# A change to a kernel

A Trainium2 kernel in raw Bass. Each change is traced through the code before it is run; then its result is given, and at the end why.

## The inputs

From the reference program:

~~~python
kernel_name = 'mk_adaln_ffn_d1_seqx_r2_4e4282'
~~~

The reference program's inputs, by name, type and shape:

~~~text
x: float32 [8, 512, 512]
cond_256: float32 [8, 128]
L0_cond_q_right: float32 [4, 128]
L0_cond_spectral_gate: float32 [1, 1, 1, 128]
L0_ffn_gate_w: float32 [8, 512]
L0_ffn_w1: float32 [8, 512, 512]
L0_ffn_w2: float32 [8, 512, 512]
~~~

## The kernel

This version passes the check below. Parts that the changes do not touch are left out, as marked.

~~~python
import numpy as np
from contextlib import ExitStack
import concourse.bass as bass
from concourse import mybir
FP32 = mybir.dt.float32
F32R = mybir.dt.float32r
FP16 = mybir.dt.float16
U32 = mybir.dt.uint32
I32 = mybir.dt.int32
ALU = mybir.AluOpType
ACT = mybir.ActivationFunctionType
AX = mybir.AxisListType
P = 128
B, T_SEQ, D = 8, 512, 512
N = B * T_SEQ
NT = N // P
E, F = 8, 512
CAP = N // E
C4 = D // P
F4 = F // P
S4 = CAP // P
LAST = E - 1
TG = 512
NG = N // TG
TPG = TG // P
CHUNKS = ((0, 8), (8, 16), (16, 24), (24, 32))
GW = 32
XRING = 4
KV, KA = 4, 3
KT = KV + KA
ROUNDS = 7
TC = P // E
NR = NT + 1
ZW = 3 * E
UNASSIGNED = 16.0
SPARE = CAP
EARLY = 7 * N // 8
NEPS = 1e-8
THRESHOLD = 0.9
KEY_ULP = 2.0 ** -23
ABOVE = 2.0 ** -24 * (1 + 2.0 ** -20)
G8, G9 = 2.0 ** -8, 2.0 ** -9
WIDTH, WIDTH1 = 0.25, 0.125
BINS = ([(0.0, 0.0 - G9)] + [(31 * k * G8, 31 * k * G8 - G9) for k in range(1, 8)]
        + [(1.25, 1.5 - G9), (447 * G8, 447 * G8 - G9), (2.25, 682 * G8), (745 * G8, 745 * G8 - G9), (3.375, 3.75 - G9),
           (4.375, 1228 * G8), (5.375, 1493 * G8), (6.375, 1755 * G8), (7.375, 2015 * G8), (8.5, 8.5 - WIDTH)])
TL = len(BINS) - 1
SPLIT = 1.25
NL = TL * E
def table(*columns):
    spans, at = {}, 0
    for name, width in columns:
        spans[name] = (at, at + width)
        at += width
    return spans, at
CF, NCF = table(("ident", P))
CG, NCG = table(("sel", E), ("slot", S4), ("start", KT), ("need", KT), ("step", ROUNDS * KT), ("offset", ROUNDS * KT),
                ("tops", NL))
CA, NCA = table(("same", P), ("ones", P), ("levels", NL))
CH, NCH = table(("iota", CAP), ("chunks", P), ("lower", P), ("diff", P), ("shift", P), ("nwrap", P), ("wrap", P),
                ("rowbase", 2))
QA, QB, QG = 13, 29, 45
QS = QG + E * C4
NQ = QS + 32
SA = [[1, -1, -1, -1], [1, 1, -1, 1], [1, 1, 1, -1], [1, -1, 1, 1]]
SB = [[1, 1, 1, 1], [-1, 1, -1, 1], [-1, 1, 1, -1], [-1, -1, 1, 1]]
def build(nc, xt_d, x_d, small_d, w1_d, w2_d, cf_d, cg_d, ca_d, ch_d, out_d):
    probs_d = nc.dram_tensor("probs_scratch", (N * ZW, 1), FP32, kind="Internal").ap()
    ctx = ExitStack()
    with ctx:
        ctx.enter_context(nc.allow_low_precision(reason="counts up to 256 are exact in float16"))
        def sb(name, shape, dt=FP32):
            return ctx.enter_context(nc.sbuf_tensor(name, shape, dt))
        def sem(name):
            return ctx.enter_context(nc.semaphore(name))
        cf = sb("cf", [P, NCF])
        cg = sb("cg", [P, NCG])
        ca = sb("ca", [P, NCA], FP16)
        ch = sb("ch", [P, NCH], FP16)
        small = sb("small", [P, NQ])
        cfv = lambda k: cf[:, CF[k][0]:CF[k][1]]
        cgv = lambda k: cg[:, CG[k][0]:CG[k][1]]
        cav = lambda k: ca[:, CA[k][0]:CA[k][1]]
        chv = lambda k: ch[:, CH[k][0]:CH[k][1]]
        sq = sb("sq", [P, 12])
        nrm = sb("nrm", [P, 12])
        facA = sb("facA", [P, 4, 4])
        facB = sb("facB", [P, 4, 4])
        ham = sb("ham", [P, 4, 4, 4])
        rot = sb("rot", [P, 4, 4])
        gprod = sb("gprod", [P, C4, E, C4])
        gfold = sb("gfold", [P, C4, GW])
        region = sb("region", [P, XRING * C4 * TG])
        xt = region[:, :].rearrange("p (r c n) -> p r c n", r=XRING, c=C4)
        probs = sb("probs", [P, NT, ZW])
        key = sb("key", [P, NT, E])
        cent = sb("cent", [P, 2, TPG * 2, E])
        key16 = sb("key16", [P, TPG * 2, E], FP16)
        rmax = sb("rmax", [P, 2, TPG * 2])
        rsum = sb("rsum", [P, 2, TPG * 2])
        csum = sb("csum", [P, TPG * 2, E])
        left = sb("left", [P, TPG * 2, E])
        below = sb("below", [P, NL])
        top = sb("top", [P, 1])
        keys = sb("keys", [P, N // TC])
        hits = region[:, 0:KT * N // TC // 2].bitcast(FP16).rearrange("p (k n) -> p k n", k=KT)
        base = sb("base", [P, 2, KT])
        thr = sb("thr", [P, 2, KT])
        nxt = sb("nxt", [P, KT])
        cnt = sb("cnt", [P, 2, KT], FP16)
        passed = sb("passed", [P, KT])
        best = sb("best", [P, 1])
        edge = sb("edge", [P, 2])
        scale = sb("scale", [P, 3])
        tb = sb("tb", [P, E])
        mask = sb("mask", [P, E, 2, NT], FP16)
        seg = sb("seg", [P, E * 2 * NT], FP16)
        incl = sb("incl", [P, E, 2, NT], FP16)
        rows = sb("rows", [P, E, 2, NR], FP16)
        begin = sb("begin", [P, E, 2])
        after = [sb(f"after{i}", [P, 2, CAP], FP16) for i in range(2)]
        before_slot = sb("before_slot", [P, S4, NT], FP16)
        tabf = sb("tabf", [P, S4])
        tabg = sb("tabg", [P, S4])
        tabx = sb("tabx", [P, S4])
        scat = sb("scat", [P, E, S4], U32)
        gath = sb("gath", [P, E, S4], U32)
        pidx = sb("pidx", [P, E, S4], U32)
        w1raw = sb("w1raw", [P, 2, C4, F])
        w2raw = sb("w2raw", [P, F4, D])
        w1rot = sb("w1rot", [P, C4, F])
        w1h = [sb(f"w1h{i}", [P, C4, F], F32R) for i in range(2)]
        w1l = [sb(f"w1l{i}", [P, C4, F], F32R) for i in range(2)]
        w2h = [sb(f"w2h{i}", [P, F4, D], F32R) for i in range(2)]
        w2l = [sb(f"w2l{i}", [P, F4, D], F32R) for i in range(2)]
        xg = [sb("xg", [P, S4, D])[:, :, :], region[:, 0:S4 * D].rearrange("p (s d) -> p s d", s=S4)]
        xh = sb("xh", [P, C4, CAP], F32R)
        xl = sb("xl", [P, C4, CAP], F32R)
        hf = sb("hf", [P, 2, CAP])
        hh = sb("hh", [P, F4, CAP], F32R)
        hl = sb("hl", [P, F4, CAP], F32R)
        score = sb("score", [P, 2, S4])
        ysb = sb("ysb", [P, S4, D])
        warm = sb("warm", [P, 1])
        ahead = xg[0][:, 0, :].bitcast(FP16)[:, 0:2 * TPG * 2 * E * (E - 1)].rearrange("p (b t e k) -> p b t e k", b=2, e=E, k=E - 1)
        mass = xg[0][:, 1, 0:TPG * 2 * E * (E - 1)].rearrange("p (t e k) -> p t e k", e=E, k=E - 1)
        lev = [sb("lev", [P, TPG * 2, NL], FP16)[:, :, :],
               xg[0][:, 2:4, :].rearrange("p s d -> p (s d)").bitcast(FP16)[:, 0:TPG * 2 * NL].rearrange("p (t l) -> p t l", l=NL)]
        parts = hf[:, :, 0:P]
        diag = ysb[:, :, :].rearrange("p s d -> p (s d)").rearrange("p (q c) -> p q c", c=P)
        bank = [ctx.enter_context(nc.psum_tensor(f"bank{i}", [P, 512], FP32)) for i in range(8)]
# ... lines 152 to 154 left out
        pbank, lbank, rbank, nbank = bank[1:3], [bank[0], bank[3]], bank[4:6], bank[7]
        fbank, kbank, cbank, obank, dbank = [bank[i] for i in (0, 3, 4, 5)], bank[6], bank[1:3], bank[3], bank[7]
        HALF = CAP // 2
        halved = lambda a, n: a[:, 2 * (n % 2):2 * (n % 2) + 2, HALF * (n // 2):HALF * (n // 2 + 1)]
        tiled = lambda a, e, n: halved(a, n) if e == 0 else a[:, n, :]
        paired = lambda a, e: a.rearrange("p (f n) -> p f n", f=2) if e == 0 else a
        starts_of = lambda n, e0, e1: (obank[:, 0:2 * (e1 - e0)] if n == 0 else
# ... lines 162 to 175 left out
        thr_ready, cnt_v, cnt_a, cnt_mm = sem("thr_ready"), sem("cnt_v"), sem("cnt_a"), sem("cnt_mm")
# ... lines 177 to 190 left out
        def _(sp):
            sp.dma_start(small[:, :], small_d).then_inc(small_in, 16)
            def load_x(g):
                if g >= XRING:
                    sp.wait_ge(parts_mm, g - XRING + 1)
                sp.dma_start(xt[:, g % XRING], xt_d[g]).then_inc(xt_in[g % XRING], 16)
            def load_w1(e):
                if e >= 2:
                    sp.wait_ge(w1_rot, C4 * (e - 1))
                sp.dma_start(w1raw[:, e % 2], w1_d[e]).then_inc(w1_in[e % 2], 16)
            def load_w2(e):
                if e >= 1:
                    sp.wait_ge(w2_lo, e)
                if e == 1:
                    sp.wait_ge(xt_mm, S4)
                sp.dma_start(w2raw[:, :, :], w2_d[e]).then_inc(w2_in, 16)
# ... lines 207 to 210 left out
            for g in range(2, NG):
                load_x(g)
            sp.dma_start(cg[:, :], cg_d).then_inc(cg_in, 16)
            sp.dma_start(ch[:, :], ch_d).then_inc(ch_in, 16)
            load_w1(0)
# ... lines 216 to 231 left out
        def _(pool):
            nc.gpsimd.memset(after[0][:, 0, :], 0.0).then_inc(blank_ready, 1)
            def gather_x(e):
                pool.wait_ge(gath_ready, e + 1)
                if e >= 2:
                    pool.wait_ge(xt_mm, C4 * (e - 1))
                for s in range(S4):
                    pool.indirect_dma_start(xg[e % 2][:, s, :], None, x_d,
                                            bass.IndirectOffsetOnAxis(gath[:, e, s:s + 1], 0)).then_inc(xg_in[e % 2][s], 16)
            def gather_scores(e):
                pool.wait_ge(slots_ready, e + 1)
                if e >= 2:
                    pool.wait_ge(y_ev, S4 * (e - 1))
                for s in range(S4):
                    pool.indirect_dma_start(score[:, e % 2, s:s + 1], None, probs_d,
                                            bass.IndirectOffsetOnAxis(pidx[:, e, s:s + 1], 0)).then_inc(score_in[e % 2], 16)
            def scatter(e, s):
                if 1 <= e < LAST and s == 0:
                    for k in range(S4):
                        pool.wait_ge(added[k], 16 * e)
                pool.wait_ge(y_ev, S4 * e + s + 1)
                pool.indirect_dma_start(out_d, bass.IndirectOffsetOnAxis(scat[:, e, s:s + 1], 0), ysb[:, s, :], None,
                                        compute_op=ALU.add if e < LAST else ALU.bypass).then_inc(added[s], 16)
            def gather_sums():
                pool.wait_ge(xt_mm, C4 * LAST)
                for k in range(S4):
                    pool.wait_ge(added[k], 16 * LAST)
                for s in range(S4):
                    pool.indirect_dma_start(xg[E % 2][:, s, :], None, out_d,
                                            bass.IndirectOffsetOnAxis(scat[:, LAST, s:s + 1], 0)).then_inc(xg_in[E % 2][s], 16)
# ... lines 262 to 277 left out
        def _(act):
            act.wait_ge(squares, 1)
            nc.scalar.activation(nrm[:, 4:6], nrm[:, 2:4], ACT.Sqrt).then_inc(roots, 1)
            def w1_first(e, j):
                if j == 0:
                    act.wait_ge(w1_in[e % 2], 16 * (e // 2 + 1))
                    act.wait_ge(w1_lo, C4 * e)
                nc.scalar.activation(w1rot[:, j, :], w1raw[:, e % 2, 0, :], ACT.Copy, scale=rot[:, j, 0:1]).then_inc(w1_term, 1)
            def w1_high(e, j):
                act.wait_ge(w1_rot, C4 * e + j + 1)
                if e >= 2:
                    act.wait_ge(h_mm, F4 * (e - 1))
                nc.scalar.activation(w1h[e % 2][:, j, :], w1rot[:, j, :], ACT.Copy).then_inc(w1_hi, 1)
            def w2_high(e):
                act.wait_ge(w2_in, 16 * (e + 1))
                if e >= 2:
                    act.wait_ge(y_mm, S4 * (e - 1))
                nc.scalar.activation(w2h[e % 2][:, :, :], w2raw[:, :, :], ACT.Copy).then_inc(w2_hi, 1)
            def x_high(e, j):
                act.wait_ge(xt_mm, C4 * e + j + 1)
                nc.scalar.activation(xh[:, j, :], xbank[j % 2][:, :], ACT.Copy).then_inc(x_hi, 1)
            def x_high0(s):
                act.wait_ge(xt_mm, s + 1)
                nc.scalar.activation(xh[:, :, s * P:(s + 1) * P], x0bank(s), ACT.Copy).then_inc(x_hi, 1)
            def hidden(e, f):
                n = F4 * e + f
                act.wait_ge(h_mm, n + 1)
                if n >= 2:
                    act.wait_ge(h_lo, n - 1)
                nc.scalar.activation(hf[:, n % 2, :], hbank[n % 2][:, :], ACT.Gelu).then_inc(h_act, 1)
                act.wait_ge(h_act, n + 1)
                if e >= 1:
                    act.wait_ge(y_mm, S4 * e)
                nc.scalar.activation(tiled(hh, e, f), paired(hf[:, n % 2, :], e), ACT.Copy).then_inc(h_hi, 1)
            def y_out(e, s):
                n = S4 * e + s
                act.wait_ge(y_mm, n + 1)
                if s == 0:
                    act.wait_ge(score_in[e % 2], 16 * S4 * (e // 2 + 1))
                if e >= 1:
                    act.wait_ge(added[s], 16 * e)
                nc.scalar.activation(ysb[:, s, :], ybank[n % 2][:, :], ACT.Copy,
                                     scale=score[:, e % 2, s:s + 1]).then_inc(y_ev, 1)
            nc.scalar.activation(warm[:, :], small[:, 0:1], ACT.Exp)
            def diagonal(j):
                if j == 0:
                    act.wait_ge(rot_ready, 1)
                    act.wait_ge(cf_in, 16)
                for i in range(C4):
                    last = nc.scalar.activation(diag[:, j * C4 + i, :], cfv("ident"), ACT.Copy, scale=rot[:, j, i:i + 1])
                last.then_inc(diag_ready, 1)
            def part_out(g):
                act.wait_ge(parts_mm, g + 1)
                if g >= 2:
                    act.wait_ge(logits_mm, g - 1)
                nc.scalar.activation(parts[:, g % 2, :], pbank[g % 2][:, 0:P], ACT.Copy).then_inc(parts_ev, 1)
            def exp(c):
                act.wait_ge(centred, c + 1)
                nc.scalar.activation(cent[:, c % 2], cent[:, c % 2], ACT.Exp).then_inc(exped, 1)
            def w1_folded(j):
                act.wait_ge(fold_mm, j + 1)
                nc.scalar.activation(w1rot[:, j, :], fbank[j][:, :], ACT.Copy).then_inc(w1_rot, 1)
            def rows_out(n, e0, e1):
                act.wait_ge(rows_mm, n + 1)
                w = e1 - e0
                nc.scalar.activation(rows[:, e0:e1, :, 0:NT],
                                     dbank[:, 0:2 * w * NT].rearrange("p (e m t) -> p e m t", m=2, t=NT),
                                     ACT.Copy).then_inc(rows_ready, 1)
                if n == 1:
                    nc.scalar.activation(begin[:, e0:e1], starts_of(n, e0, e1), ACT.Copy).then_inc(begin_ready, 1)
            g = 0
            for c, (_, hi) in enumerate(CHUNKS):
                while g < hi // TPG:
                    if g < C4:
                        diagonal(g)
                    part_out(g)
                    g += 1
                exp(c)
            for r in range(ROUNDS):
                act.wait_ge(thr_ready, r + 1)
                if r >= 2:
                    act.wait_ge(cnt_mm, r - 1)
                for k in range(KV, KT):
                    last = nc.scalar.activation(hits[:, k, :], keys[:, :], ACT.Sign, bias=thr[:, r % 2, k:k + 1],
                                                accum_out=cnt[:, r % 2, k:k + 1])
                last.then_inc(cnt_a, 1)
                if r % 2 == 1:
                    w1_folded(r // 2)
                elif r >= 2:
                    w1_high(0, r // 2 - 1)
            w1_folded(3)
            w1_high(0, 3)
            rows_out(0, 0, 2)
            w2_high(0)
            nc.scalar.activation(warm[:, :], cfv("ident")[:, 0:1], ACT.Gelu)
            x_high0(0)
            x_high0(1)
            rows_out(1, 2, E)
            x_high0(2)
            w1_first(1, 0)
            for e in range(E):
                more = e + 1 < E
                hidden(e, 0)
                if e == 0:
                    x_high0(3)
                if more:
                    w1_first(e + 1, 1)
                hidden(e, 1)
                if more:
                    w1_high(e + 1, 0)
                hidden(e, 2)
                if more:
                    w1_high(e + 1, 1)
                    w1_first(e + 1, 2)
                hidden(e, 3)
                if more:
                    x_high(e + 1, 0)
# ... lines 395 to 408 left out
        def _(dve):
            steps = [0]
            def then(ins):
                steps[0] += 1
                ins.then_inc(dve_step, 1)
                dve.wait_ge(dve_step, steps[0])
            def rotate_w1(e, j):
                dst = w1rot[:, j, :]
                dve.wait_ge(w1_term, C4 * (e - 1) + j + 1)
                for i in range(1, C4):
                    ins = nc.vector.scalar_tensor_tensor(dst, w1raw[:, e % 2, i, :], rot[:, j, i:i + 1], dst,
                                                         ALU.mult, ALU.add)
                    if i < C4 - 1:
                        then(ins)
                ins.then_inc(w1_rot, 1)
            def w1_low(e, j0, j1):
                dve.wait_ge(w1_hi, C4 * e + j1)
                nc.vector.tensor_tensor(w1l[e % 2][:, j0:j1, :], w1rot[:, j0:j1, :], w1h[e % 2][:, j0:j1, :].bitcast(FP32),
                                        ALU.subtract).then_inc(w1_lo, j1 - j0)
            def w2_low(e):
                dve.wait_ge(w2_hi, e + 1)
                nc.vector.tensor_tensor(w2l[e % 2][:, :, :], w2raw[:, :, :], w2h[e % 2][:, :, :].bitcast(FP32),
                                        ALU.subtract).then_inc(w2_lo, 1)
            def x_low(e, j):
                dve.wait_ge(x_hi, C4 * e + j + 1)
                nc.vector.tensor_tensor(xl[:, j, :], xbank[j % 2][:, :], xh[:, j, :].bitcast(FP32),
                                        ALU.subtract).then_inc(x_lo, 1)
            def x_low0(s):
                dve.wait_ge(x_hi, s + 1)
                nc.vector.tensor_tensor(xl[:, :, s * P:(s + 1) * P], x0bank(s), xh[:, :, s * P:(s + 1) * P].bitcast(FP32),
                                        ALU.subtract).then_inc(x_lo, 1)
            def h_low(e, f):
                n = F4 * e + f
                dve.wait_ge(h_hi, n + 1)
                nc.vector.tensor_tensor(tiled(hl, e, f), paired(hf[:, n % 2, :], e), tiled(hh, e, f).bitcast(FP32),
                                        ALU.subtract).then_inc(h_lo, 1)
            def slots_after(e):
                if e < 2:
                    dve.wait_ge(off_mm, 1)
                    first = starts_of(0, 0, 2)[:, e]
                else:
                    dve.wait_ge(begin_ready, 1)
                    dve.wait_ge(v_mm, e - 1)
                    first = begin[:, e]
                for m in range(2):
                    last = nc.vector.tensor_scalar(after[e % 2][:, m, :], chv("iota"), first[:, m:m + 1], None, ALU.is_ge)
                last.then_inc(after_ready, 1)
            def slot_tables(e):
                dve.wait_ge(v_mm, e + 1)
                then(nc.vector.tensor_tensor(before_slot[:, :, :], vbank[:, :, 0:NT],
                                             cgv("slot").unsqueeze(2).to_broadcast([P, S4, NT]), ALU.is_le))
                then(nc.vector.tensor_reduce(tabg[:, :], before_slot[:, :, :], AX.X, ALU.add))
                nc.vector.tensor_tensor(gath[:, e, :], tabg[:, :], vbank[:, :, NT], ALU.add).then_inc(gath_ready, 1)
                then(nc.vector.tensor_tensor(tabf[:, :], tabg[:, :], vbank[:, :, NT], ALU.add))
                then(nc.vector.tensor_scalar(tabg[:, :], tabf[:, :], float(N - 1), None, ALU.min))
                nc.vector.tensor_scalar(pidx[:, e, :], tabg[:, :], float(ZW), float(e), ALU.mult, ALU.add)
                then(nc.vector.scalar_tensor_tensor(tabx[:, :], tabf[:, :], float(N), cgv("slot"), ALU.is_ge, ALU.mult))
                nc.vector.tensor_tensor(scat[:, e, :], tabf[:, :], tabx[:, :], ALU.add).then_inc(slots_ready, 1)
            def count_tokens(e0, e1, edges=tb):
                w = e1 - e0
                flat = lambda x: x[:, e0:e1].rearrange("p e m t -> p (e m t)")
                for m, op in enumerate((ALU.is_lt, ALU.is_equal)):
                    ins = nc.vector.tensor_tensor(mask[:, e0:e1, m, :], key[:, :, e0:e1].rearrange("p t e -> p e t"),
                                                  edges[:, e0:e1].unsqueeze(2).to_broadcast([P, w, NT]), op)
                then(ins)
                nc.vector.tensor_tensor_scan(flat(incl), seg[:, 0:w * 2 * NT], flat(mask), 0.0, ALU.mult,
                                             ALU.add).then_inc(incl_ready, 1)
            nc.vector.memset(gfold[:, :, :], 0.0)
            dve.wait_ge(small_in, 16)
            then(nc.vector.tensor_tensor(sq[:, :], small[:, 0:12], small[:, 0:12], ALU.mult))
            nc.vector.tensor_reduce(nrm[:, 0:1], sq[:, 0:8], AX.X, ALU.add)
            then(nc.vector.tensor_reduce(nrm[:, 1:2], sq[:, 8:12], AX.X, ALU.add))
            nc.vector.tensor_scalar(nrm[:, 2:4], nrm[:, 0:2], NEPS, None, ALU.add).then_inc(squares, 1)
            nc.vector.tensor_tensor(facA[:, :, :].rearrange("p i k -> p (i k)"), small[:, QA:QB], small[:, QS:QS + 16], ALU.mult)
            then(nc.vector.tensor_tensor(facB[:, :, :].rearrange("p j k -> p (j k)"), small[:, QB:QG], small[:, QS + 16:NQ], ALU.mult))
# ... lines 484 to 492 left out
            then(nc.vector.tensor_scalar(nrm[:, 10:11], nrm[:, 9:10], small[:, 12:13], 4.0, ALU.mult, ALU.mult))
            nc.vector.tensor_scalar(rot[:, :, :], rot[:, :, :], nrm[:, 10:11], None, ALU.mult).then_inc(rot_ready, 1)
            dve.wait_ge(rot_ready, 1)
            gw = small[:, QG:QS].rearrange("p (e c) -> p e c", c=C4)
            then(nc.vector.tensor_tensor(gprod[:, :, :, :], rot[:, :, :].unsqueeze(2).to_broadcast([P, C4, E, C4]),
                                         gw.unsqueeze(1).to_broadcast([P, C4, E, C4]), ALU.mult))
            nc.vector.tensor_reduce(gfold[:, :, 0:E], gprod[:, :, :, :], AX.X, ALU.add).then_inc(gate_folded, 1)
            then(nc.vector.memset(seg[:, :], 1.0))
            nc.vector.memset(seg[:, :].rearrange("p (g t) -> p g t", t=NT)[:, :, 0:1], 0.0)
            def windows(c, first):
                a = probs[:, CHUNKS[c][0]:CHUNKS[c][1], first:first + E]
                return bass.AP(a.tensor, a.offset, [a.ap[0], a.ap[1], [1, E], [1, E - 1]])
            def centre(c):
                b = c % 2
                logits = lbank[b][:, 0:TPG * 2 * GW].rearrange("p (t x) -> p t x", x=GW)[:, :, 0:E]
                dve.wait_ge(logits_mm, 2 * (c + 1))
                then(nc.vector.tensor_reduce(rmax[:, b], logits, AX.X, ALU.max))
                nc.vector.tensor_tensor(cent[:, b], logits, rmax[:, b].unsqueeze(2).to_broadcast([P, TPG * 2, E]),
                                        ALU.subtract).then_inc(centred, 1)
            def assign(c):
                b, w, sl = c % 2, TPG * 2, slice(*CHUNKS[c])
# ... lines 514 to 527 left out
                nc.vector.tensor_scalar(left[:, :, :], csum[:, :, :], THRESHOLD, UNASSIGNED, ALU.is_ge,
                                        ALU.mult).then_inc(prob_ready, 1)
                dve.wait_ge(prob_ready, c + 1)
            def order_keys(c):
                b, w, sl = c % 2, TPG * 2, slice(*CHUNKS[c])
                dve.wait_ge(rank_mm, c + 1)
                then(nc.vector.scalar_tensor_tensor(key[:, sl], rbank[b][:, 0:w * E].rearrange("p (t e) -> p t e", e=E), 1.0,
                                                    probs[:, sl, 0:E], ALU.add, ALU.subtract))
                then(nc.vector.tensor_tensor(key16[:, :, :], key[:, sl], left[:, :, :], ALU.max))
                if c == 0:
                    dve.wait_ge(ca_in, 16)
                if c >= 2:
                    dve.wait_ge(lev_mm, c - 1)
                nc.vector.tensor_tensor(lev[b].rearrange("p t (l e) -> p t l e", e=E),
                                        cav("levels").rearrange("p (l e) -> p l e", e=E).unsqueeze(1).to_broadcast([P, w, TL, E]),
                                        key16[:, :, :].unsqueeze(2).to_broadcast([P, w, TL, E]), ALU.is_gt).then_inc(lev_ready, 1)
                dve.wait_ge(lev_ready, c + 1)
            def close_keys(c):
                sl = slice(*CHUNKS[c])
                nc.vector.tensor_tensor(key[:, sl], key[:, sl], left[:, :, :], ALU.max).then_inc(key_ready, 1)
                dve.wait_ge(key_ready, c + 1)
            centre(0)
            for c in range(len(CHUNKS)):
                assign(c)
                order_keys(c)
                if c + 1 < len(CHUNKS):
                    centre(c + 1)
                close_keys(c)
            table = lambda k, r: cgv(k)[:, r * KT:(r + 1) * KT]
            dve.wait_ge(cg_in, 16)
            nc.vector.tensor_copy(base[:, 0, :], cgv("start"))
            nc.vector.tensor_tensor(thr[:, 0, :], cgv("start"), table("offset", 0), ALU.add)
            dve.wait_ge(lev_mm, len(CHUNKS))
            then(nc.vector.scalar_tensor_tensor(below[:, :], nbank[:, 0:NL], float(CAP), cgv("tops"), ALU.is_lt, ALU.mult,
                                                accum_out=top[:, :]))
            dve.wait_ge(key_mm, 1)
            then(nc.vector.tensor_scalar(scale[:, 0:1], top[:, :], SPLIT, -2.0, ALU.is_ge, ALU.add))
            nc.vector.tensor_scalar(keys[:, :], kbank[:, 0:N // TC], top[:, 0:1], scale[:, 0:1], ALU.subtract,
                                    ALU.mult).then_inc(thr_ready, 1)
            dve.wait_ge(thr_ready, 1)
            for r in range(ROUNDS):
                now, new = r % 2, (r + 1) % 2
                if r >= 2:
                    dve.wait_ge(cnt_mm, r - 1)
                for k in range(KV):
                    last = nc.vector.tensor_scalar(hits[:, k, :], keys[:, :], thr[:, now, k:k + 1], None, ALU.is_ge, ALU.add,
                                                   accum_out=cnt[:, now, k:k + 1])
                last.then_inc(cnt_v, 1)
                if r == 0:
                    nc.vector.tensor_scalar(scale[:, 1:2], scale[:, 0:1], 3.0, -0.5, ALU.add, ALU.mult)
                    nc.vector.tensor_scalar(scale[:, 2:3], scale[:, 0:1], 3.0, -0.5 * KEY_ULP, ALU.add, ALU.mult)
                else:
                    then(nc.vector.scalar_tensor_tensor(base[:, now, :], table("step", r - 1), best[:, :], base[:, new, :],
                                                        ALU.mult, ALU.add))
                if r + 1 < ROUNDS:
                    nc.vector.tensor_tensor(nxt[:, :], base[:, now, :], table("offset", r + 1), ALU.add)
                else:
                    nc.vector.tensor_scalar(edge[:, 0:1], base[:, now, 0:1], scale[:, 1:2], top[:, 0:1], ALU.mult, ALU.add)
                dve.wait_ge(cnt_mm, r + 1)
                then(nc.vector.scalar_tensor_tensor(passed[:, :], cbank[now][:, 0:KT], 0.0, cgv("need"), ALU.add,
                                                    ALU.is_ge, accum_out=best[:, :]))
                if r + 1 < ROUNDS:
                    nc.vector.scalar_tensor_tensor(thr[:, new, :], table("step", r), best[:, :], nxt[:, :], ALU.mult,
                                                   ALU.add).then_inc(thr_ready, 1)
                    dve.wait_ge(thr_ready, r + 2)
                else:
                    nc.vector.scalar_tensor_tensor(edge[:, 1:2], scale[:, 2:3], best[:, :], edge[:, 0:1],
                                                   ALU.mult, ALU.add).then_inc(base_ready, 1)
            w1_low(0, 0, 1)
            dve.wait_ge(tb_mm, 1)
            dve.wait_ge(ch_in, 16)
            count_tokens(0, 2, kbank)
            nc.vector.tensor_copy(tb[:, :], kbank[:, 0:E])
            nc.vector.tensor_copy(rows[:, :, :, NT], chv("rowbase").unsqueeze(1).to_broadcast([P, E, 2])).then_inc(rows_ready, 1)
            slots_after(0)
            w1_low(0, 1, 2)
            slot_tables(0)
            slots_after(1)
            w1_low(0, 2, 3)
            slot_tables(1)
            w1_low(0, 3, C4)
            count_tokens(2, E)
            x_low0(0)
            x_low0(1)
            x_low0(2)
            slots_after(2)
            w2_low(0)
            for e in range(E):
                more, later = e + 1 < E, e + 2 < E
                if e >= 1:
                    w2_low(e)
                if e >= 1 and more:
                    rotate_w1(e + 1, 0)
                if e >= 1 and later:
                    slots_after(e + 2)
                h_low(e, 0)
                if e == 0:
                    x_low0(3)
                    slot_tables(2)
                    rotate_w1(1, 0)
                elif more:
                    rotate_w1(e + 1, 1)
                h_low(e, 1)
                if e == 0:
                    rotate_w1(1, 1)
                elif later:
                    slot_tables(e + 2)
                h_low(e, 2)
# ... lines 636 to 647 left out
            def y_sum(s):
                n = S4 * LAST + s
                dve.wait_ge(y_mm, n + 1)
                if s == 0:
                    dve.wait_ge(score_in[LAST % 2], 16 * S4 * (LAST // 2 + 1))
                dve.wait_ge(added[s], 16 * LAST)
                dve.wait_ge(xg_in[E % 2][s], 16 * (E // 2 + 1))
                nc.vector.scalar_tensor_tensor(ysb[:, s, :], ybank[n % 2][:, :], score[:, LAST % 2, s:s + 1], xg[E % 2][:, s, :],
                                               ALU.mult, ALU.add).then_inc(y_ev, 1)
            for s in range(S4):
                y_sum(s)
        @block.tensor
        def _(pe):
            ident = cfv("ident")
            def slot_rows(e):
                pe.wait_ge(after_ready, e + 1)
                pe.wait_ge(rows_ready, 2 if e < 2 else 3)
                if e >= 1:
                    pe.wait_ge(slots_ready, e)
                for s in range(S4):
                    for m in range(2):
                        last = nc.tensor.matmul(vbank[:, s, :], after[e % 2][:, m, s * P:(s + 1) * P], rows[:, e, m, :],
                                                start=(m == 0), stop=(m == 1))
                last.then_inc(v_mm, 1)
            def transpose_x(e, chunks):
                for s in range(S4):
                    pe.wait_ge(xg_in[e % 2][s], 16 * (e // 2 + 1))
                for j in chunks:
                    if e >= 1 and C4 * e + j >= C4 + 2:
                        pe.wait_ge(x_lo, C4 * e + j - 1)
                    elif e == 1:
                        pe.wait_ge(x_lo, C4)
                    for s in range(S4):
                        last = nc.tensor.transpose(xbank[j % 2][:, s * P:(s + 1) * P], xg[e % 2][:, s, j * P:(j + 1) * P], ident)
                    last.then_inc(xt_mm, 1)
            def transpose_x0(s):
                pe.wait_ge(xg_in[0][s], 16)
                for j in range(C4):
                    last = nc.tensor.transpose(x0bank(s)[:, j, :], xg[0][:, s, j * P:(j + 1) * P], ident)
                last.then_inc(xt_mm, 1)
            def keep_clock(n, spare, blank=None):
                at, row = (cav("ones"), chv("iota")) if blank is None else (blank[:, 0:P], blank)
                for _ in range(n):
                    nc.tensor.matmul(spare[:, :], at, row, start=True, stop=True)
            def split_product(dst, ah, al, bh, bl, first, last):
                nc.tensor.matmul(dst, ah, bh, start=first, stop=False)
                nc.tensor.matmul(dst, ah, bl, start=False, stop=False)
                return nc.tensor.matmul(dst, al, bh, start=False, stop=last)
            def layer1(e, f):
# ... lines 697 to 708 left out
                for j in range(C4):
                    if f == 0:
                        pe.wait_ge(x_lo, C4 * e + j + 1)
                    last = nc.tensor.matmul(dst, w1h[e % 2][:, j, fs], xl[:, j, :], start=False, stop=(j == C4 - 1))
                last.then_inc(h_mm, 1)
            def layer1_half(n):
                if n == 0:
# ... lines 716 to 721 left out
                for i in range(2):
# ... lines 723 to 730 left out
                    for j in range(C4):
                        last = nc.tensor.matmul(dst, w1h[0][:, j, fs], xl[:, j, ns], start=False, stop=(j == C4 - 1))
                last.then_inc(h_mm, 1)
            def layer2(e, s):
                if s == 0:
# ... lines 736 to 740 left out
                for f in range(F4):
                    if e == 0:
                        if f == 0:
                            pe.wait_ge(h_lo, 2 if s < 2 else F4)
                    elif s == 0:
                        pe.wait_ge(h_lo, F4 * e + f + 1)
                    last = split_product(ybank[n % 2][:, :], hh[:, f, ss], hl[:, f, ss],
                                         w2h[e % 2][:, f, :], w2l[e % 2][:, f, :], f == 0, f == F4 - 1)
                last.then_inc(y_mm, 1)
            def gate(g):
                pe.wait_ge(xt_in[g % XRING], 16 * (g // XRING + 1))
                if g >= 2:
                    pe.wait_ge(parts_ev, g - 1)
                for j in range(C4):
                    for u in range(TPG):
                        last = nc.tensor.matmul(pbank[g % 2][u * GW:(u + 1) * GW, 0:P], gfold[:, j, :],
                                                xt[:, g % XRING, j, u * P:(u + 1) * P], start=(j == 0), stop=(j == C4 - 1))
                last.then_inc(parts_mm, 1)
            def logits_by_token(g):
                c = g // 2
                if c >= 2 and g % 2 == 0:
                    pe.wait_ge(centred, c - 1)
                pe.wait_ge(parts_ev, g + 1)
                at = g % 2 * P
                nc.tensor.transpose(lbank[c % 2][:, at:at + P], parts[:, g % 2, :], ident).then_inc(logits_mm, 1)
            def count_ahead(c):
                pe.wait_ge(ahead_ready, c + 1)
                for k in range(E - 1):
                    last = nc.tensor.matmul(rbank[c % 2][:, 0:TPG * 2 * E], cav("same"), ahead[:, c % 2, :, :, k],
                                            start=(k == 0), stop=(k == E - 2))
                last.then_inc(rank_mm, 1)
            def count_levels(c):
                pe.wait_ge(lev_ready, c + 1)
                for t in range(TPG * 2):
                    last = nc.tensor.matmul(nbank[:, 0:NL], cav("ones"), lev[c % 2][:, t, :],
                                            start=(c == 0 and t == 0), stop=(c == len(CHUNKS) - 1 and t == TPG * 2 - 1))
                last.then_inc(lev_mm, 1)
            def fold(j, i):
                term = nc.tensor.matmul(fbank[j][:, :], diag[:, j * C4 + i, :], w1raw[:, 0, i, :],
                                        start=(i == 0), stop=(i == C4 - 1))
                if i == C4 - 1:
                    term.then_inc(fold_mm, 1)
            def folds(q0, q1):
                for q in range(q0, q1):
                    fold(q // C4, q % C4)
# ... lines 786 to 815 left out
            def turn_keys(h):
                pe.wait_ge(key_ready, 2 * (h + 1))
                return nc.tensor.transpose(kbank[:, h * P:(h + 1) * P],
                                           key[:, h * TC:(h + 1) * TC, :].rearrange("p t e -> p (t e)"), ident)
# ... lines 820 to 830 left out
            nc.tensor.matmul(kbank[:, 0:E], edge[:, 1:2].to_broadcast([P, P]), cgv("sel"),
                             start=True, stop=True).then_inc(tb_mm, 1)
# ... lines 833 to 848 left out
            count_before(0, 0, 2)
            keep_clock(2, cbank[1])
            slot_rows(0)
            keep_clock(9, cbank[1])
            slot_rows(1)
            keep_clock(8, cbank[1])
            transpose_x0(0)
            keep_clock(3, cbank[1])
            transpose_x0(1)
            count_before(1, 2, E)
            transpose_x0(2)
            for e in range(E):
                if e == 0:
                    layer1_half(0)
                    transpose_x0(3)
                    slot_rows(2)
                    layer1_half(1)
                    layer1_half(2)
                    layer1_half(3)
                else:
                    layer1(e, 0)
                    layer1(e, 1)
                    if e + 2 < E:
                        slot_rows(e + 2)
                    layer1(e, 2)
                    layer1(e, 3)
                if e + 1 < E:
                    transpose_x(e + 1, (0, 1))
                layer2(e, 0)
                if e == 0:
                    layer2(e, 1)
                if e + 1 < E:
                    transpose_x(e + 1, (2, 3))
                for s in range(2 if e == 0 else 1, S4):
                    layer2(e, s)
def shape_constants():
    p = np.arange(P)
    cf = np.zeros((P, NCF), np.float32)
    cg = np.zeros((P, NCG), np.float32)
    ca = np.zeros((P, NCA), np.float16)
    ch = np.zeros((P, NCH), np.float16)
    cf[:, slice(*CF["ident"])] = np.eye(P)
    cg[:, slice(*CG["sel"])] = p[:, None] == np.arange(E)[None]
    k = np.arange(KT)
    act = k >= KV
    sign = np.where(act, -1.0, 1.0)
    lead = WIDTH1 - G9
    tops = np.array([o + WIDTH1 - lead if at < SPLIT else o + WIDTH - 2 * lead for at, o in BINS])
    cg[:, slice(*CG["start"])] = -2 * lead * sign
    cg[:, slice(*CG["need"])] = np.where(act, 2.0 * CAP - N, CAP)
    for r in range(ROUNDS):
        step = WIDTH * float(KT + 1) ** -(r + 1)
        cg[:, CG["step"][0] + r * KT:CG["step"][0] + (r + 1) * KT] = sign * step
        cg[:, CG["offset"][0] + r * KT:CG["offset"][0] + (r + 1) * KT] = sign * ((k + 1) * step - act * KEY_ULP / 2)
    cg[:, slice(*CG["tops"])] = np.repeat(np.diff(tops), E)[None] * (np.arange(NL)[None] % E == p[:, None] % E)
    cg[:, slice(*CG["slot"])] = p[:, None] + np.arange(S4)[None] * P
    ca[:, slice(*CA["same"])] = np.eye(P)
    ca[:, slice(*CA["ones"])] = 1
    ca[:, slice(*CA["levels"])] = np.repeat([at for at, _ in BINS[1:]], E)[None]
    ch[:, slice(*CH["iota"])] = np.arange(CAP)[None]
    above = p[:, None] == p[None] - 1
    corner = (p[:, None] == P - 1) & (p[None] == 0)
    ch[:, slice(*CH["diff"])] = np.eye(P) - above
    ch[:, slice(*CH["shift"])] = above
    ch[:, slice(*CH["nwrap"])] = -1.0 * corner
    ch[:, slice(*CH["wrap"])] = corner
    ch[:, CH["rowbase"][0]] = NT * (p > 0)
    ch[:, CH["rowbase"][0] + 1] = np.where(p > 0, NT, -NT * (P - 1))
    ch[:, slice(*CH["chunks"])] = p[:, None] % E == p[None] % E
    ch[:, slice(*CH["lower"])] = p[:, None] < p[None]
    return cf, cg, ca, ch
def kernel(x, cond_256, L0_cond_q_right, L0_cond_spectral_gate, L0_ffn_gate_w, L0_ffn_w1, L0_ffn_w2):
    import concourse.bacc as bacc
    from concourse.bass_utils import run_bass_kernel_spmd
    rows = np.concatenate([np.asarray(x).reshape(N, D), np.zeros((P, D), np.float32)])
    xt = np.ascontiguousarray(rows[0:N].reshape(P, NG, TPG, C4, P).transpose(1, 4, 3, 2, 0)).reshape(NG, P, C4, TG)
    cond, right = np.asarray(cond_256).T, np.asarray(L0_cond_q_right).T
    xor = np.arange(4)[:, None] ^ np.arange(4)[None]
    gw = np.asarray(L0_ffn_gate_w).reshape(E, C4, P).transpose(2, 0, 1).reshape(P, E * C4)
    signs = np.broadcast_to(np.concatenate([np.ravel(SA), np.ravel(np.transpose(SB))]).astype(np.float32), (P, 32))
    small = np.ascontiguousarray(np.concatenate(
        [cond, right, np.asarray(L0_cond_spectral_gate).reshape(P, 1), cond[:, xor.ravel()], right[:, xor.ravel()], gw, signs],
        axis=1))
    w1 = np.ascontiguousarray(np.asarray(L0_ffn_w1).reshape(E, F, C4, P).transpose(0, 3, 2, 1))
    w2 = np.ascontiguousarray(np.asarray(L0_ffn_w2).reshape(E, D, F4, P).transpose(0, 3, 2, 1))
    cf, cg, ca, ch = shape_constants()
    nc = bacc.Bacc("TRN2", target_bir_lowering=False, num_devices=1)
    arrays, aps = {}, []
    for name, a in (("xt", xt), ("x", rows), ("small", small), ("w1", w1), ("w2", w2), ("cf", cf), ("cg", cg), ("ca", ca), ("ch", ch)):
        arrays[f"in_{name}"] = a
        aps.append(nc.dram_tensor(f"in_{name}", a.shape, mybir.dt.from_np(a.dtype), kind="ExternalInput").ap())
    out = nc.dram_tensor("out", (N + SPARE, D), FP32, kind="ExternalOutput").ap()
    build(nc, *aps, out)
    r = run_bass_kernel_spmd(nc, [arrays], core_ids=[0])
    return np.asarray(r.results[0]["out"])[0:N].reshape(B, T_SEQ, D)
~~~

## The check

Each version is built for the chip and then run in the instruction-level simulator with its race detector on. The run must end, and the outputs must be finite and agree with the reference within bounds. A version can fail by a data race, a semaphore race, a deadlock, NaN or inf, wrong values, a read of memory that it has not written, or a refusal by the build. The simulator fills memory that was never written with NaN and refuses most reads of bytes that still belong to an earlier tile.

## Change 1, to the kernel above

~~~diff
--- before.py
+++ after.py
@@ -26,9 +26,9 @@
 CHUNKS = ((0, 8), (8, 16), (16, 24), (24, 32))
 GW = 32
 XRING = 4
-KV, KA = 4, 3
-KT = KV + KA
-ROUNDS = 7
+KT = 7
+ROUNDS, COARSE = 7, 4
+KVS = (4,) * COARSE + (5,) * (ROUNDS - COARSE)
 TC = P // E
 NR = NT + 1
 ZW = 3 * E
@@ -54,7 +54,7 @@
         at += width
     return spans, at
 CF, NCF = table(("ident", P))
-CG, NCG = table(("sel", E), ("slot", S4), ("start", KT), ("need", KT), ("step", ROUNDS * KT), ("offset", ROUNDS * KT),
+CG, NCG = table(("sel", E), ("slot", S4), ("start", KT), ("need", KT), ("fineneed", KT), ("step", ROUNDS * KT), ("offset", ROUNDS * KT),
                 ("tops", NL))
 CA, NCA = table(("same", P), ("ones", P), ("levels", NL))
 CH, NCH = table(("iota", CAP), ("chunks", P), ("lower", P), ("diff", P), ("shift", P), ("nwrap", P), ("wrap", P),
@@ -112,6 +112,8 @@
         best = sb("best", [P, 1])
         edge = sb("edge", [P, 2])
         scale = sb("scale", [P, 3])
+        floor = sb("floor", [P, 1])
+        fine = sb("fine", [P, N // TC], FP16)
         tb = sb("tb", [P, E])
         mask = sb("mask", [P, E, 2, NT], FP16)
         seg = sb("seg", [P, E * 2 * NT], FP16)
@@ -357,8 +359,9 @@
                 act.wait_ge(thr_ready, r + 1)
                 if r >= 2:
                     act.wait_ge(cnt_mm, r - 1)
-                for k in range(KV, KT):
-                    last = nc.scalar.activation(hits[:, k, :], keys[:, :], ACT.Sign, bias=thr[:, r % 2, k:k + 1],
+                for k in range(KVS[r], KT):
+                    at = cgv("offset")[:, r * KT + k:r * KT + k + 1] if r == COARSE else thr[:, r % 2, k:k + 1]
+                    last = nc.scalar.activation(hits[:, k, :], (keys if r < COARSE else fine)[:, :], ACT.Sign, bias=at,
                                                 accum_out=cnt[:, r % 2, k:k + 1])
                 last.then_inc(cnt_a, 1)
                 if r % 2 == 1:
@@ -569,25 +572,38 @@
                 now, new = r % 2, (r + 1) % 2
                 if r >= 2:
                     dve.wait_ge(cnt_mm, r - 1)
-                for k in range(KV):
-                    last = nc.vector.tensor_scalar(hits[:, k, :], keys[:, :], thr[:, now, k:k + 1], None, ALU.is_ge, ALU.add,
-                                                   accum_out=cnt[:, now, k:k + 1])
+                for k in range(KVS[r]):
+                    at = table("offset", r)[:, k:k + 1] if r == COARSE else thr[:, now, k:k + 1]
+                    last = nc.vector.tensor_scalar(hits[:, k, :], (keys if r < COARSE else fine)[:, :], at, None, ALU.is_ge,
+                                                   ALU.add, accum_out=cnt[:, now, k:k + 1])
                 last.then_inc(cnt_v, 1)
                 if r == 0:
                     nc.vector.tensor_scalar(scale[:, 1:2], scale[:, 0:1], 3.0, -0.5, ALU.add, ALU.mult)
                     nc.vector.tensor_scalar(scale[:, 2:3], scale[:, 0:1], 3.0, -0.5 * KEY_ULP, ALU.add, ALU.mult)
+                elif r == COARSE:
+                    nc.vector.tensor_scalar(edge[:, 0:1], floor[:, :], scale[:, 1:2], top[:, 0:1], ALU.mult, ALU.add)
+                elif r == COARSE + 1:
+                    then(nc.vector.tensor_scalar(base[:, now, :], table("step", r - 1), best[:, :], None, ALU.mult))
                 else:
                     then(nc.vector.scalar_tensor_tensor(base[:, now, :], table("step", r - 1), best[:, :], base[:, new, :],
                                                         ALU.mult, ALU.add))
-                if r + 1 < ROUNDS:
+                if r + 1 == ROUNDS:
+                    nc.vector.tensor_scalar(edge[:, 0:1], base[:, now, 0:1], scale[:, 2:3], edge[:, 0:1], ALU.mult, ALU.add)
+                elif r != COARSE and r != COARSE - 1:
                     nc.vector.tensor_tensor(nxt[:, :], base[:, now, :], table("offset", r + 1), ALU.add)
-                else:
-                    nc.vector.tensor_scalar(edge[:, 0:1], base[:, now, 0:1], scale[:, 1:2], top[:, 0:1], ALU.mult, ALU.add)
                 dve.wait_ge(cnt_mm, r + 1)
-                then(nc.vector.scalar_tensor_tensor(passed[:, :], cbank[now][:, 0:KT], 0.0, cgv("need"), ALU.add,
+                then(nc.vector.scalar_tensor_tensor(passed[:, :], cbank[now][:, 0:KT], 0.0,
+                                                    cgv("need" if r < COARSE else "fineneed"), ALU.add,
                                                     ALU.is_ge, accum_out=best[:, :]))
-                if r + 1 < ROUNDS:
-                    nc.vector.scalar_tensor_tensor(thr[:, new, :], table("step", r), best[:, :], nxt[:, :], ALU.mult,
+                if r + 1 == COARSE:
+                    then(nc.vector.scalar_tensor_tensor(floor[:, :], table("step", r)[:, 0:1], best[:, :], base[:, now, 0:1],
+                                                        ALU.mult, ALU.add))
+                    nc.vector.tensor_scalar(fine[:, :], keys[:, :], floor[:, 0:1], 1.0 / KEY_ULP, ALU.subtract,
+                                            ALU.mult).then_inc(thr_ready, 1)
+                    dve.wait_ge(thr_ready, r + 2)
+                elif r + 1 < ROUNDS:
+                    after_r = table("offset", r + 1) if r == COARSE else nxt[:, :]
+                    nc.vector.scalar_tensor_tensor(thr[:, new, :], table("step", r), best[:, :], after_r, ALU.mult,
                                                    ALU.add).then_inc(thr_ready, 1)
                     dve.wait_ge(thr_ready, r + 2)
                 else:
@@ -890,16 +906,18 @@
     cf[:, slice(*CF["ident"])] = np.eye(P)
     cg[:, slice(*CG["sel"])] = p[:, None] == np.arange(E)[None]
     k = np.arange(KT)
-    act = k >= KV
-    sign = np.where(act, -1.0, 1.0)
+    signs = [np.where(k >= kv, -1.0, 1.0) for kv in KVS]
+    sign = signs[0]
     lead = WIDTH1 - G9
     tops = np.array([o + WIDTH1 - lead if at < SPLIT else o + WIDTH - 2 * lead for at, o in BINS])
     cg[:, slice(*CG["start"])] = -2 * lead * sign
-    cg[:, slice(*CG["need"])] = np.where(act, 2.0 * CAP - N, CAP)
+    for name, kv in (("need", KVS[0]), ("fineneed", KVS[-1])):
+        cg[:, slice(*CG[name])] = np.where(k >= kv, 2.0 * CAP - N, CAP)
     for r in range(ROUNDS):
-        step = WIDTH * float(KT + 1) ** -(r + 1)
-        cg[:, CG["step"][0] + r * KT:CG["step"][0] + (r + 1) * KT] = sign * step
-        cg[:, CG["offset"][0] + r * KT:CG["offset"][0] + (r + 1) * KT] = sign * ((k + 1) * step - act * KEY_ULP / 2)
+        unit = KEY_ULP if r < COARSE else 1.0
+        step = WIDTH * float(KT + 1) ** -(r + 1) / KEY_ULP * unit
+        cg[:, CG["step"][0] + r * KT:CG["step"][0] + (r + 1) * KT] = signs[r] * step
+        cg[:, CG["offset"][0] + r * KT:CG["offset"][0] + (r + 1) * KT] = signs[r] * ((k + 1) * step - (k >= KVS[r]) * unit / 2)
     cg[:, slice(*CG["tops"])] = np.repeat(np.diff(tops), E)[None] * (np.arange(NL)[None] % E == p[:, None] % E)
     cg[:, slice(*CG["slot"])] = p[:, None] + np.arange(S4)[None] * P
     ca[:, slice(*CA["same"])] = np.eye(P)
~~~

### Trace

1. The hunks in order.
- Constants: `KV, KA` go. `KT = 7`, `COARSE = 4` and `KVS = (4,4,4,4,5,5,5)` come in.
- `CG` gains `fineneed`, 7 columns.
- SBUF gains `floor` [P,1] fp32 and `fine` [P,256] fp16.
- ScalarE rounds: range `KVS[r]..KT`, source `keys` or `fine`, bias from `offset` at r = 4.
- VectorE rounds: the same choice of source and threshold. `edge[:, 0:1]` is begun at r = 4, `base` restarts at r = 5, `floor` and `fine` are made at r = 3, and `fineneed` applies from r = 4.
- `shape_constants`: per-round signs, `fineneed`, and `step` and `offset` in units of 1 from r = 4.

2. Space. The large tensors are region 32768, w1raw 16384, w2raw 8192, w1rot 8192, w1h/w1l/w2h/w2l 65536, xg 8192, xh/xl 16384, hf 4096, hh/hl 16384 and ysb 8192, which add to 184320 bytes.
The medium ones are cf 512, cg 1060, ca 784, ch 2564, small 436, gprod+gfold 1024, probs 3072, key 1024, cent 512, key16 128, csum+left 512, below 544, keys 1024, mask+seg+incl 3072, rows 1056, begin 64, after 4096, before_slot 256 and the index tables 384. They add to 22124.
Small ones are near 1100, and the new pair adds 516. The total is about 208060, against about 208 KiB by the Trainium skill's SBUF page. It fits as printed.

3. Is the `CG` layout consistent between host and kernel? Both sides go through `CG[...]`. `NCG` grows by 7 on both, and `cg` is loaded whole. `fineneed` is filled by the `for name, kv` loop. Every column has a writer.

4. Table values. For r < 4 the step is 0.25·8^-(r+1), unchanged: r = 3 gives 2^-14. For r ≥ 4 it is 2^23·0.25·8^-(r+1): r = 4 gives 64, r = 5 gives 8, r = 6 gives 1. After round 3 the interval is 2^-14, which is 512 units of `KEY_ULP`, so eight steps of 64 cover it. Offsets at r = 4 are 64..320 for k = 0..4, and -(384-0.5), -(448-0.5) for k = 5, 6. The signs match `KVS[4] = 5`.

5. Round recurrences. At r = 3, now = 1. `base[:, 1]` is updated with `then`, and `nxt` is skipped. After `cnt_mm` ≥ 4, `floor = step(3)[0]*best + base[1,0]`, where column 0 has positive sign. This is under `then`, so `fine` reads a finished `floor`.
At r = 4 the thresholds are `offset(4)`. Afterwards `thr[:, 1] = step(4)*best + offset(5)`.
At r = 5, `base[:, 1] = step(4)*best`, with `best` still that of round 4, then `nxt = base + offset(6)` and `thr[:, 0] = step(5)*best + nxt`.
At r = 6, `base[:, 0] = step(5)*best + base[:, 1]`. Every column carries one sign throughout r = 4..6. The recurrence is right.

6. Edge. At r = 4, `edge0 = floor*scale1 + top`. At r = 6, `edge0 += base*scale2`, and last `edge1 = scale2*best + edge0`. `scale2` is `KEY_ULP*scale1`, so this equals the old sum. `floor` is a multiple of 2^-14 and the added parts are multiples of 8 ulp before the last step, so no new rounding appears at these magnitudes. `edge[:, 0:1]` from r = 4 has several `then` waits on later VectorE instructions before r = 6 reads it. The final read of `edge0` lies behind `then(passed...)`.

7. Semaphore counts. `thr_ready` is 1 before the loop, then 2, 3, 4 after r = 0, 1, 2. At r = 3 the `fine` instruction makes it 5, and VectorE waits `r + 2` = 5. r = 4 and r = 5 make 6 and 7. ScalarE waits r+1 = 5 for round 4 and so sees `fine` complete. Round 6 waits for 7, which arrives. No deadlock.

8. Ownership of column 4. `hits[:, 4, :]` and `cnt[:, x, 4]` are written by ScalarE in r = 0..3 and by VectorE from r = 4. Does anything order them? VectorE enters r = 4 after `dve.wait_ge(cnt_mm, 4)`. The PE lines that raise `cnt_mm` are left out. They consume all seven columns of `cnt`, and their wait on `cnt_a` is unseen. With that wait, ScalarE's round 3 is complete before VectorE's round 4. The WAR of PE's round 2 read of `cnt[:, 0]` is covered by the same wait. No fault is printed.

9. Does ScalarE read `cg` safely? Its bias at r = 4 comes from `cg`, for which the shown ScalarE code has no own wait. VectorE did `dve.wait_ge(cg_in, 16)` before raising `thr_ready`, and ScalarE waits on `thr_ready`. That chain orders it.

10. Operand legality. `fine` fp16 in, fp16 hits out, fp32 [P,1] thresholds, all SBUF. Every pointer pair in one instruction is fp32. The `base` instruction at r = 5 has one pointer and None. Nothing illegal is visible. Whether any left-out line uses `KV` cannot be seen.

11. Range of `fine`. The write is `(keys - floor) * 2^23` into FP16. Near the floor the results are integers up to 512, exact in fp16. Far values: `keys = (key - top) * scale` with scale -1 or -2. Keys closed by `left` are `UNASSIGNED = 16.0`, and `top` is at most about 8.5. For such an element `keys` is at most about -7.5, and times 2^23 that is about -6.3e7. The fp16 limit is 65504, which corresponds to a distance of only 65504·2^-23 = 0.0078 from `floor`. Almost every element is farther away, so the conversion yields -inf or, for low keys, +inf. No min or max clamps stand between.

12. Does the infinity hurt the result? `is_ge` of ±inf against a finite threshold gives 1 or 0, and Sign of ±inf plus a finite bias gives ±1. The counts stay right and no inf-inf or 0·inf arises, so the outputs would be finite and correct if the overflow is tolerated. The stored tensor `fine` itself, however, holds infinities on all inputs, at the instruction that ends round 3. The Trainium skill does not say that a VectorE write to fp16 saturates.

13. Weighing. The search arithmetic, the semaphores and the space close. The one certain irregularity is step 11: infinities in an intermediate tensor on every schedule, before any output exists. If non-finite intermediates are refused, the run stops. If they are tolerated or saturated, the version gives the right answer. The forecast leans narrowly to a stop on inf, with the riskiest tolerated access being the round 4 reads of `fine`, ordered by `thr_ready` ≥ 5.

Verdict before the run: it produces NaN or inf (chance of passing: 46 in 100).

### Result

The version produced NaN or inf.

~~~text
NonfiniteError: fine has 32737 nonfinite elements, 99.9053955078125%
~~~

## Trying a fix

Step 11 found it: the 32737 nonfinite elements of `fine`, 99.905% of its 32768, are distances from `floor` beyond fp16's reach after scaling. This repair bounds both sides in fp32 before the fp16 write, wider than the 512-unit interval.

~~~diff
--- before.py
+++ after.py
@@ -599,5 +599,7 @@
                     then(nc.vector.scalar_tensor_tensor(floor[:, :], table("step", r)[:, 0:1], best[:, :], base[:, now, 0:1],
                                                         ALU.mult, ALU.add))
-                    nc.vector.tensor_scalar(fine[:, :], keys[:, :], floor[:, 0:1], 1.0 / KEY_ULP, ALU.subtract,
+                    then(nc.vector.tensor_scalar(keys[:, :], keys[:, :], floor[:, 0:1], 1024.0 * KEY_ULP, ALU.subtract,
+                                                 ALU.min))
+                    nc.vector.tensor_scalar(fine[:, :], keys[:, :], -1024.0 * KEY_ULP, 1.0 / KEY_ULP, ALU.max,
                                             ALU.mult).then_inc(thr_ready, 1)
                     dve.wait_ge(thr_ready, r + 2)
~~~

All of `fine` now lies in -1024..1024, where fp16 holds integers exactly, and every threshold stays below 512 in size, so no comparison changes. No space is added. The new risk is the in-place write of `keys`: ScalarE's round 3 reads it, likely ordered through `cnt_a` and `cnt_mm` as the reuse of `thr` is. A left-out reader of `keys` or a hidden rounding fault weighs little. Chance of passing: 88 in 100.

The patched version passed the check.

The run confirms finite outputs within bounds and no detected race on the in-place write of `keys`; the patched version was not run on a chip. The forecast guessed at left-out lines for the order behind ScalarE's round 3. The patch cures the overflow and keeps the FP16 copy and the per-round split. It gives up the unclamped `keys` after round 3 and puts one more instruction, with its wait, between `floor` and `fine`.

## Why change 1 failed

The rule is the FP16 range, which ends at 65504, plus the checker's refusal here of the nonfinite values in the intermediate tensor `fine`, as the message shows. Before the change, FP32 `keys` were compared in every round and no FP16 copy of `keys` existed. Infinities keep the right side of `is_ge`, so counts might survive; harm on a chip is unclear and not run.

The trace in hindsight. The forecast was right, and step 11 decided it. The message settles for `fine` the doubt of step 13, whether nonfinite intermediates are refused. Step 2 has a false number, "cg 1060": 8 + 4 + 21 + 98 + 136 = 267 columns, 1068 bytes. Its sum also leaves out `lev`, 8 x 136 x 2 = 2176 bytes, so "The total is about 208060" should be about 210244, still below about 208 KiB; the patched version adds no space. Step 8 rested on the left-out PE lines. Step 12's claim that outputs would be "finite and correct" if the overflow is tolerated is not run.

To carry over. When a change stores a rescaled difference in FP16, multiply the farthest element, sentinel values included, by the scale and compare with 65504, then check that the near values stay exact.
